# A change to a kernel

A Trainium2 kernel in raw Bass. Each change is traced through the code before it is run; then its result is given, and at the end why.

## The inputs

From the reference program:

~~~python
kernel_name = 'mk_xattn_ffn_d2_seqx_r4_0bff32'
~~~

The reference program's inputs, by name, type and shape:

~~~text
x: float32 [8, 512, 256]
ctx_2048: float32 [8, 1024, 512]
mask_BxS2_ik0: int32 [8, 1024]
L0_xattn_Wq: float32 [256, 1024]
L0_xattn_Wkv: float32 [512, 2048]
L0_xattn_null_kv: float32 [2, 64]
L0_xattn_Wout: float32 [1024, 256]
L0_xattn_ln_scale: float32 [256]
L0_xattn_ln_bias: float32 [256]
L0_ffn_w_gate: float32 [1024, 256]
L0_ffn_w_up: float32 [1024, 256]
L0_ffn_w_down: float32 [256, 1024]
L1_xattn_b: float32 [1]
L1_ffn_w1: float32 [256, 1024]
L1_ffn_b1: float32 [1024]
L1_ffn_w2: float32 [1024, 256]
L1_ffn_b2: float32 [256]
~~~

## The kernel

This version passes the check below. Parts that the changes do not touch are left out, as marked.

~~~python
from contextlib import ExitStack
import numpy as np
import concourse.bass as bass
from concourse import mybir
from concourse.alu_op_type import AluOpType as ALU
F32 = mybir.dt.float32
F32R = mybir.dt.float32r
BF16 = mybir.dt.bfloat16
I32 = mybir.dt.int32
ACT = mybir.ActivationFunctionType
AX_X = mybir.AxisListType.X
P = 128
D = 256
DC = D // P
S = 512
QT = S // P
M = 1024
MT = M // P
C = 512
CC = C // P
SLOT = 1024
HALF = S // 2
def identity(nc, pool, ident, sem):
    nc.gpsimd.memset(ident[:, :], 0.0).then_inc(sem, 1)
    pool.wait_ge(sem, 1)
    nc.gpsimd.affine_select(out=ident[:, :], in_=ident[:, :], compare_op=ALU.not_equal, fill=1.0,
                            base=0, pattern=[[-1, P]], channel_multiplier=1).then_inc(sem, 1)
def alone(eng):
    eng.nop(nofuse=True)
def cross_attention_16(nc, batches, x, ctx, Wq, Wkv, null_kv, Wout, ln_scale, ln_bias, x1):
    HEADS, DH = 16, 64
    INNER = HEADS * DH
    PAIRS = HEADS // 2
# ... lines 34 to 44 stand in the diff
    assert PER_QUAD % 2 == 0 and PER_BATCH % 2 == 0
    class At:
        def __init__(self, b, q, odd, last_quad, final):
            self.b, self.q, self.odd, self.final = b, q, odd, final
            self.last_quad, self.last = last_quad, last_quad and odd == 1
            self.more = not (self.last and final)
            self.par = odd
            self.names = ((LAST if self.more else FINAL) if self.last else ODD) if odd else EVEN
        def even(self):
            return At(self.b, self.q, 0, self.last_quad, self.final)
        def next_quad(self):
            return (0 if self.last_quad else self.q + 1), self.b * QUADS + (self.q + 1)
        def slot(self, name):
# ... lines 58 to 67 stand in the diff
            return self.b * (PAIRS * STEPS) + self.q * (2 * STEPS) + (self.odd * STEPS + s)
        def half(self, h):
            return self.b * (PAIRS * 2) + self.q * 4 + (2 * self.odd + h)
        def bank0(self, s):
            return self.b * BANK0 + self.q * (2 * STEPS + 4) + (self.odd * (STEPS + 2) + s + 1)
        def bank0_norm(self, h):
            return self.b * BANK0 + self.q * (2 * STEPS + 4) + (self.odd * (STEPS + 2) + STEPS + 1 + h)
    def odd_offset(odd):
        return len(EVEN) if odd else 0
    def head_slot(name):
        n = HEAD.index(name)
        return n % 2, n // 2
    def all_pairs(eng, body):
        def quad(b, q, last_quad, final):
            body(At(b, q, 0, last_quad, final))
            body(At(b, q, 1, last_quad, final))
        def batch(b, first, final):
            if first:
                quad(b, 0, False, final)
            with eng.Fori(1 if first else 0, QUADS - 1) as q:
                quad(b, q, False, final)
            quad(b, QUADS - 1, True, final)
        batch(0, True, False)
# ... lines 91 to 94 left out
    with ExitStack() as es:
# ... lines 96 to 111 left out
        ctx_in = [sb(f"ctx_in{i}", [P, 2, C]) for i in range(2)]
        cT = [sb(f"cT{i}", [P, CC, M], F32R) for i in "hl"]
        x_in, xn = sb("x_in", [P, QT, D]), sb("xn", [P, QT, D])
        xT = [sb(f"xT{i}", [P, DC, S], F32R) for i in "hl"]
        stats, mv, rstd = ([sb(f"{n}{i}", [P, QT, w]) for i in "xy"] for n, w in (("stats", 6), ("mv", 2), ("rstd", 1)))
        k_raw, q_raw = sb("k_raw", [P, M]), sb("q_raw", [P, 2, S])
        kst = [[sb(f"kst{i}{e}", [P, M], F32R) for e in range(2)] for i in range(2)]
        qs = [[sb(f"qs{i}{w}", [P, 2, S], F32R) for w in "hl"] for i in range(2)]
# ... lines 120 to 131 left out
        oT = sb("oT", [P, PAIRS, S])
# ... lines 133 to 135 left out
        slot = [es.enter_context(nc.psum_tensor(f"a_slot{i}", [P, SLOT], F32)) for i in range(2)]
# ... lines 137 to 143 left out
        slot_full, slot_free = [sem(f"slot_full{i}") for i in range(2)], [sem(f"slot_free{i}") for i in range(2)]
        tb_full, tb_free = [sem(f"tb_full{i}") for i in range(2)], [sem(f"tb_free{i}") for i in range(2)]
# ... lines 146 to 162 left out
        def _(sp):
# ... lines 164 to 171 left out
            def load_context(b, g):
                if not (isinstance(b, int) and b == 0 and g < 2):
# ... lines 174 to 186 left out
            def residual(b):
                if not (isinstance(b, int) and b == 0):
# ... lines 189 to 200 left out
            def body(at):
                if not (at.last_quad and at.final):
                    nq, quad = at.next_quad()
                    if at.last_quad and not at.odd:
# ... lines 205 to 208 left out
                    load_kq(at.pair(2), nq * (2 * P) + at.odd * P)
                    if not at.odd:
# ... lines 211 to 221 left out
        def _(pool):
# ... lines 223 to 243 left out
            def split_kq(pair, par, k_slot, q_slot):
                pool.wait_ge(slot_free[k_slot[0]], k_slot[1] + 1)
                alone(pool)
                for e in range(2):
                    nc.gpsimd.tensor_scalar(kst[par][e][:, :], k_raw[:, :], 1.0, 0.0, ALU.mult, ALU.add
                                            ).then_inc(k_hi, 1)
                pool.wait_ge(slot_free[q_slot[0]], q_slot[1] + 1)
                alone(pool)
                split(q_raw[:, :, :], [t[:, :, :] for t in qs[par]], q_split, pair * 2)
# ... lines 253 to 270 left out
            split_kq(0, 0, head_slot("K1'"), head_slot("Q'"))
            split_weights_kq(1)
            def body(at):
                if at.last and at.more:
                    root(0, at.b + 1)
                if at.more:
                    split_kq(at.pair(1), 1 - at.par, at.slot("K1'"), at.slot("Q'"))
                if not (at.last_quad and at.final):
                    split_weights_kq(at.pair(2))
                    if not at.odd:
                        i, n = at.slot("V1")
# ... lines 282 to 288 left out
        def _(pe):
            def acquire(where):
                i, n = where
                pe.wait_ge(slot_free[i], n)
# ... lines 293 to 319 left out
            def queries(where, pair):
                pe.wait_ge(wq_split, pair * 2 + 2)
                out = acquire(where)
                for e in range(2):
                    for c in range(DC):
                        both = [w[:, c * 2 + e, :, :].rearrange("p r d -> p (r d)") for w in wq]
                        mm = three(out[:, e * S:(e + 1) * S], both, [t[:, c, :] for t in xT], c == 0, c == DC - 1)
                mm.then_inc(slot_full[where[0]], 1)
            def values(where, quad, i):
                if i == 0:
                    pe.wait_ge(wv_split, quad * 2 + 2)
                out = acquire(where)
                for t in range(4):
                    m = (4 * i + t) * P
                    for c in range(CC):
                        mm = three(out[:, t * 256:(t + 1) * 256], [a[:, c, m:m + P] for a in cT],
                                   [w[:, c, :] for w in wv], c == 0, c == CC - 1)
                mm.then_inc(slot_full[where[0]], 1)
            def null_scores(where, b):
                pe.wait_ge(slot_free[where[0]], where[1] + 1)
# ... lines 340 to 344 left out
                mm.then_inc(tb_full[0], 1)
            def scores(where, pair, par, s):
                t, e = s // 2, s % 2
                if s == 0:
                    pe.wait_ge(k_lo, pair * 2 + 2)
                    pe.wait_ge(q_split, pair * 2 + 2)
                out = acquire(where)
                for n in range(2):
                    for w in range(2):
                        mm = nc.tensor.matmul(out[:, n * 512:(n + 1) * 512], qs[par][w][:, e, t * P:(t + 1) * P],
                                              kst[par][e][:, n * 512:(n + 1) * 512], start=(w == 0), stop=(w == 1))
                mm.then_inc(slot_full[where[0]], 1)
            def transposes(at, s):
                i, n = at.score_slot(s)
                pe.wait_ge(slot_free[i], n + 1)
                for k in range(2):
                    pe.wait_ge(tb_free[k], at.bank0(s) if k == 0 else at.step(s))
                    for j in range(4):
                        m = (4 * k + j) * P
                        mm = nc.tensor.transpose(tb[k][:, j * P:(j + 1) * P], p[s % 2][:, m:m + P], ident[:, :])
                    mm.then_inc(tb_full[k], 1)
            def weighted_values(at, h, quarter):
                if quarter == 0:
                    pe.wait_ge(tb_free[0], at.bank0(4 * h + 3) + 1)
                    pe.wait_ge(tb_free[1], at.step(4 * h + 3) + 1)
                    if h == 0:
                        at_even = at.even()
                        for name in ("V0", "V1"):
                            i, n = at_even.slot(name)
                            pe.wait_ge(slot_free[i], n + 1)
                    pe.wait_ge(norm_done, at.half(0))
                for k in range(2 * quarter, 2 * quarter + 2):
                    for e in range(2):
                        col = at.odd * P + e * DH
                        mm = nc.tensor.matmul(pv[h][e * DH:(e + 1) * DH, 0:HALF], v[:, k, col:col + DH], pt[h][:, e, k, :],
                                              start=(k == 0), stop=(k == MT - 1))
                if quarter == 3:
                    mm.then_inc(pv_done, 1)
            def spread_norms(at, h):
                pe.wait_ge(r_done, at.half(h) * 3 + 3)
                pe.wait_ge(tb_free[0], at.bank0_norm(h))
                out = tb[0][:, :].rearrange("p (w q) -> p w q", w=2)
                for w in range(2):
                    for t in range(2):
                        src = rmat[:, h, w, 2 * t:2 * t + 2, :].rearrange("p e d -> p (e d)")
                        mm = nc.tensor.transpose(out[:, w, t * P:(t + 1) * P], src, ident[:, :])
                mm.then_inc(tb_full[0], 1)
            def output(at):
                where = at.slot("OUT")
                out = acquire(where)
                pe.wait_ge(norm_done, at.half(2))
                for t in range(QT):
                    for j in range(PAIRS):
                        mm = nc.tensor.matmul(out[:, t * D:(t + 1) * D], oT[:, j, t * P:(t + 1) * P], wout[:, j, :],
                                              start=(j == 0), stop=(j == PAIRS - 1))
                mm.then_inc(slot_full[where[0]], 1)
            pe.wait_ge(ident_done, 2)
            for g in range(4):
                context_slot(head_slot(f"C{g}"), 0, g)
            x_slot(head_slot("X"), 0)
            for n in range(2):
                keys(head_slot(f"K{n}'"), 0, n)
            queries(head_slot("Q'"), 0)
# ... lines 408 to 419 stand in the diff
                        if s == 4:
# ... lines 421 to 436 stand in the diff
                spread_norms(at, 0)
                for quarter in range(4):
                    weighted_values(at, 1, quarter)
# ... lines 440 to 450 stand in the diff
            def filled(where):
                i, n = where
                act.wait_ge(slot_full[i], n + 1)
                return slot[i]
            def copy_k(where, pair, n):
                src = filled(where)
                if n == 0:
                    act.wait_ge(k_lo, pair * 2)
                    act.wait_ge(k_hi, pair * 2)
                nc.scalar.copy(k_raw[:, n * 512:(n + 1) * 512], src[:, 0:512]).then_inc(slot_free[where[0]], 1)
            def copy_q(where, pair):
                src = filled(where)
                act.wait_ge(q_split, pair * 2)
                nc.scalar.copy(q_raw[:, :, :], src[:, :].rearrange("p (e m) -> p e m", e=2)
                               ).then_inc(slot_free[where[0]], 1)
            def exponent(where, step, s):
                act.wait_ge(bias_done, step + 1)
                src = filled(where)
                nc.scalar.activation(p[s % 2][:, :], src[:, :], ACT.Exp, bias=bias[:, s:s + 1], scale=SCALE,
                                     accum_out=dsum[:, s:s + 1]).then_inc(slot_free[where[0]], 1)
            def store_turned(at, s):
                act.wait_ge(tb_full[0], at.bank0(s) + 1)
                h, t, e = s // 4, (s // 2) % 2, s % 2
                nc.scalar.copy(pt[h][:, e, 0:4, t * P:(t + 1) * P],
                               tb[0][:, :].rearrange("p (k q) -> p k q", k=4)).then_inc(tb_free[0], 1)
            def null_exponent(at, h):
                act.wait_ge(z_done, at.half(h) + 1)
                nc.scalar.activation(p0[:, 4 * h:4 * h + 4], zb[:, 4 * h:4 * h + 4], ACT.Exp).then_inc(p0_done, 1)
            def copy_norm(at, h):
                act.wait_ge(tb_full[0], at.bank0_norm(h) + 1)
                act.wait_ge(norm_done, at.half(h))
                nc.scalar.copy(rb[:, :, :], tb[0][:, :].rearrange("p (w q) -> p w q", w=2)).then_inc(tb_free[0], 1)
            def copy_hi(where, dst, c):
                src = filled(where)[:, :].rearrange("p (c m) -> p c m", c=c)
                nc.scalar.copy(dst, src).then_inc(hi_done, 1)
            for g in range(4):
                copy_hi(head_slot(f"C{g}"), cT[0][:, :, g * 256:(g + 1) * 256], CC)
            copy_hi(head_slot("X"), xT[0][:, :, :], DC)
            for n in range(2):
                copy_k(head_slot(f"K{n}'"), 0, n)
            copy_q(head_slot("Q'"), 0)
            exponent(head_slot("S0'"), 0, 0)
# ... lines 493 to 500 stand in the diff
                        if s == 4:
# ... lines 502 to 517 stand in the diff
                            nc.scalar.copy(v[:, 4 * i:4 * i + 4, :],
                                           filled(where)[:, :].rearrange("p (t n) -> p t n", t=4)
                                           ).then_inc(slot_free[where[0]], 1)
                    if s == 4:
# ... lines 522 to 531 stand in the diff
                    if at.more:
                        exponent(at.slot("S0'"), at.step(8), 0)
            all_pairs(act, body)
        @block.vector
        def _(dve):
            def filled(where):
                i, n = where
                dve.wait_ge(slot_full[i], n + 1)
                return slot[i]
            def maximum(where, step, s, par):
                src = filled(where)
                nc.vector.tensor_reduce(negmax[:, s:s + 1], src[:, :], AX_X, ALU.max, negate=True
                                        ).then_inc(max_done, 1)
                dve.wait_ge(max_done, step + 1)
                nc.vector.tensor_scalar(bias[:, s:s + 1], negmax[:, s:s + 1], SCALE, neg_null[par][:, s:s + 1],
                                        ALU.mult, ALU.min).then_inc(bias_done, 1)
            def store_turned(at, s):
                dve.wait_ge(tb_full[1], at.step(s) + 1)
                h, t, e = s // 4, (s // 2) % 2, s % 2
                nc.vector.tensor_copy(pt[h][:, e, 4:8, t * P:(t + 1) * P],
                                      tb[1][:, :].rearrange("p (k q) -> p k q", k=4)).then_inc(tb_free[1], 1)
            def key_lo(pair, par, e):
                dve.wait_ge(k_hi, pair * 2 + e + 1)
                own, other = slice(e * DH, (e + 1) * DH), slice((1 - e) * DH, (2 - e) * DH)
                nc.vector.tensor_tensor(kst[par][e][other, :], k_raw[own, :], kst[par][e][own, :].bitcast(F32),
                                        ALU.subtract).then_inc(k_lo, 1)
            def null_scores(b):
                fills = b * BANK0
                dve.wait_ge(tb_full[0], fills + 1)
# ... lines 561 to 563 left out
            def null_of_pair(pair_in_batch, pair, par):
                nc.vector.tensor_copy(neg_null[par][:, :].rearrange("p (t e) -> p t e", e=2),
                                      null_all[:, :, bass.ds(pair_in_batch * 2, 2)]).then_inc(null_ready, 1)
                dve.wait_ge(null_ready, pair + 1)
            def null_shift(at, h):
                c = slice(4 * h, 4 * h + 4)
                dve.wait_ge(bias_done, at.step(4 * h + 3) + 1)
                nc.vector.tensor_tensor(zb[:, c], bias[:, c], neg_null[at.par][:, c], ALU.subtract).then_inc(z_done, 1)
            def denominators(at, h):
# ... lines 573 to 575 left out
                i, k = at.score_slot(4 * h + 3)
                dve.wait_ge(slot_free[i], k + 1)
# ... lines 578 to 587 left out
            def normalise(at, h):
                n = at.half(h)
                dve.wait_ge(pv_done, n + 1)
                dve.wait_ge(tb_free[0], at.bank0_norm(h) + 1)
                nc.vector.tensor_tensor(tmp[:, :], pv[h][:, 0:HALF], rb[:, 0, :], ALU.mult).then_inc(tmp_done, 1)
                dve.wait_ge(tmp_done, n + 1)
                dst = oT[:, :, h * HALF:(h + 1) * HALF]
                dst = dst[:, at.q * 2 + at.odd, :] if isinstance(at.q, int) else \
                    dst[:, bass.ds(at.q * 2 + at.odd, 1), :].rearrange("p o n -> p (o n)")
                nc.vector.scalar_tensor_tensor(out=dst, in0=rb[:, 1, :], scalar=null_v[:, 0:1], in1=tmp[:, :],
                                               op0=ALU.mult, op1=ALU.add).then_inc(norm_done, 1)
# ... lines 599 to 611 left out
            def normalise_x(b):
                dve.wait_ge(rstd_done[0], b * 2 + 2)
                if not (isinstance(b, int) and b <= 1):
# ... lines 615 to 619 left out
            def write_lo(where, b, g):
                parts = [t[:, :, g * 256:(g + 1) * 256] for t in cT] if g < 4 else [t[:, :, :] for t in xT]
                src = filled(where)[:, :].rearrange("p (c m) -> p c m", c=CC if g < 4 else DC)
                dve.wait_ge(hi_done, b * 5 + (g + 1))
                nc.vector.tensor_tensor(parts[1], src, parts[0].bitcast(F32), ALU.subtract
                                        ).then_inc(slot_free[where[0]], 1)
            def normalise_y(at):
                i, n = at.slot("OUT")
                dve.wait_ge(slot_free[i], n + 1)
# ... lines 629 to 631 left out
                    ins = nc.vector.tensor_scalar(yn[:, t, :], yn[:, t, :], mv[1][:, t, 0:1], rstd[1][:, t, :],
                                                  ALU.subtract, ALU.mult)
                ins.then_inc(yn_done, 1)
            dve.wait_ge(const_loaded, 7 * 16)
            nc.vector.tensor_tensor(wq_null.rearrange("p c (h d) -> p (c h) d", h=HEADS),
                                    wq_all.rearrange("p c (h d) -> p (c h) d", h=HEADS),
                                    null_k[:, :].unsqueeze(1).to_broadcast([P, DC * HEADS, DH]), ALU.mult
                                    ).then_inc(null_done, 1)
            dve.wait_ge(null_done, 1)
            nc.vector.tensor_reduce(wn_raw[:, :, :].rearrange("p c h -> p (c h)"),
                                    wq_null.rearrange("p c (h d) -> p (c h) d", h=HEADS), AX_X, ALU.add
                                    ).then_inc(null_done, 1)
            dve.wait_ge(null_done, 2)
            nc.vector.tensor_copy(wn[0][:, :, :], wn_raw[:, :, :]).then_inc(null_done, 1)
            dve.wait_ge(null_done, 3)
            nc.vector.tensor_tensor(wn[1][:, :, :], wn_raw[:, :, :], wn[0][:, :, :].bitcast(F32), ALU.subtract
                                    ).then_inc(null_done, 1)
            x_statistics(0)
            normalise_x(0)
            for g in range(5):
                write_lo(head_slot(f"C{g}" if g < 4 else "X"), 0, g)
            for e in range(2):
# ... lines 654 to 678 stand in the diff
                            null_of_pair(at.q * 2 + (at.odd + 1), nxt, 1 - at.par)
                    if s == 5:
                        denominators(at, 0)
                    if s == 6:
# ... lines 683 to 701 stand in the diff
    F = 1024
    FC = F // P
    ROUND = 1.5 * 2.0 ** 23
    TAIL = 3
    with ExitStack() as es:
        def sb(name, shape, dt=F32):
            return es.enter_context(nc.sbuf_tensor("b_" + name, shape, dt))
        def sem(name):
            return es.enter_context(nc.semaphore("b_" + name))
        ident, identb, ones = sb("ident", [P, P]), sb("identb", [P, P], BF16), sb("ones", [P, P])
        raw = [sb(f"raw{i}", [P, 2048]) for i in range(3)]
        wsum, wmean, wscale = sb("wsum", [P, 3]), sb("wmean", [P, 3]), sb("wscale", [P, 3])
        wq = [sb(f"wq{i}", [P, 2048], BF16) for i in range(3)]
        wT = [sb(f"wT{i}", [P, 2048], BF16) for i in range(3)]
        x_in = [sb(f"x_in{i}", [P, QT, D]) for i in range(2)]
        xn, xr = sb("xn", [P, QT, D]), sb("xr", [P, QT, D])
        xq, xqT = sb("xq", [P, QT, D], BF16), sb("xqT", [P, QT, D], BF16)
        stats, mv, rstd, half = sb("stats", [P, QT, 6]), sb("mv", [P, QT, 2]), sb("rstd", [P, QT, 1]), sb("half", [P, QT, 1])
        xmax, xinv, xs = sb("xmax", [P, QT]), sb("xinv", [P, QT]), sb("xs", [P, QT])
        gscale, uscale = sb("gscale", [P, QT]), sb("uscale", [P, QT])
        sg = [sb(f"sg{i}", [P, F]) for i in range(2)]
        h = [sb(f"h{i}", [P, F]) for i in range(2)]
# ... lines 724 to 831 left out
        def _(act):
            for i, (rows, cols) in enumerate(BLOCKS):
                for part in range(2):
                    act.wait_ge(wT_full, 2 * i + part + 1)
                    nc.scalar.copy(wT[i][:, part * F:(part + 1) * F], hT[:, :]).then_inc(wT_done, 1)
            with act.Fori(0, batches // 2) as k:
                for i in range(2):
                    b = k * 2 + i
                    act.wait_ge(xT_full, b + 1)
                    nc.scalar.copy(xqT[:, :, :].rearrange("p t d -> p (t d)"), xT[:, :]).then_inc(xqT_done, 1)
                    for n in range(QT + 2):
# ... lines 843 to 851 left out
                        if n >= 2:
                            m = n - 2
                            act.wait_ge(hT_full, b * QT + (m + 1))
                            nc.scalar.copy(hqT[m % 2][:, :], hT[:, :]).then_inc(hqT_done, 1)
# ... lines 856 to 955 left out
def cross_attention_8(nc, batches, x2, ctx, mask, b_logit, x3):
    HEADS, DH = 8, 32
    GH = 4
    GROUPS = HEADS // GH
    GD = GH * DH
    STEPS = QT * GH
    US = STEPS // 2
    AHEAD = 2
    OPEN = ["K0'", "K1'", "K2'", "K3'", "Q0'", "Q1'", "S0'", "S1'"]
    EXTRA = {5: "K0'", 7: "K1'", 9: "K2'", 11: "K3'", 12: "Q0'", 13: "Q1'"}
    FILLS = []
    for s in range(STEPS):
        FILLS += [f"S{s + AHEAD}" if s + AHEAD < STEPS else f"S{s + AHEAD - STEPS}'"]
        FILLS += [EXTRA[s]] if s in EXTRA else []
    FINAL = [f"S{s}" for s in range(AHEAD, STEPS)]
    assert len(OPEN) % 2 == 0 and len(FILLS) % 2 == 0
    BIG = 3e38
    class Group:
        def __init__(self, b, g, first, last):
# ... lines 975 to 979 left out
            self.fills = FINAL if self.last else FILLS
        def slot(self, name):
            n = len(OPEN) + self.fills.index(name)
            return n % 2, self.index * (len(FILLS) // 2) + n // 2
        def score_slot(self, s):
            if s >= STEPS:
                return self.slot(f"S{s - STEPS}'")
            if s >= AHEAD:
                return self.slot(f"S{s}")
            n = len(OPEN) - AHEAD + s
            return n % 2, self.index * (len(FILLS) // 2) + n // 2
        def step(self, s):
            return self.index * STEPS + s
# ... lines 993 to 1017 left out
    def wait(eng, semaphore, value):
        if not isinstance(value, int) or value > 0:
            eng.wait_ge(semaphore, value)
    with ExitStack() as es:
# ... lines 1022 to 1035 left out
        qT = [sb(f"qT{g}", [P, GH, S], F32R) for g in range(GROUPS)]
# ... lines 1037 to 1042 left out
        slot = [es.enter_context(nc.psum_tensor(f"c_slot{i}", [P, SLOT], F32)) for i in range(2)]
# ... lines 1044 to 1047 left out
        slot_full, slot_free = [sem(f"slot_full{i}") for i in range(2)], [sem(f"slot_free{i}") for i in range(2)]
        tb_full, tb_free = [sem(f"tb_full{i}") for i in range(2)], [sem(f"tb_free{i}") for i in range(2)]
# ... lines 1050 to 1152 left out
        def _(pe):
            def acquire(where):
                wait(pe, slot_free[where[0]], where[1])
# ... lines 1156 to 1173 left out
            def scores(where, g, s, operands=()):
                for i, n in operands:
                    pe.wait_ge(slot_free[i], n + 1)
                out = acquire(where)
                t, e = s // GH, s % GH
                for n in range(2):
                    mm = nc.tensor.matmul(out[:, n * 512:(n + 1) * 512], qT[g][:, e, t * P:(t + 1) * P],
                                          kT[g][:, e, n * 512:(n + 1) * 512], start=True, stop=True)
                mm.then_inc(slot_full[where[0]], 1)
            def transposes(gr, s):
                pe.wait_ge(exp_done, gr.step(s) + 1)
                for k in range(2):
                    wait(pe, tb_free[k], gr.step(s))
                    for j in range(4):
                        m = (4 * k + j) * P
                        mm = nc.tensor.transpose(tb[k][:, j * P:(j + 1) * P], p[s % 2][:, m:m + P], ident[:, :])
                    mm.then_inc(tb_full[k], 1)
            def weighted_values(b, g, h, unit, k):
                if k == 0:
                    for i in range(2):
                        pe.wait_ge(tb_free[i], unit * US + US)
                    pe.wait_ge(v_loaded[g], b * 16 + 16)
                    wait(pe, scaled, unit - 1)
                for e in range(GH):
                    mm = nc.tensor.matmul(pv[h][e * DH:(e + 1) * DH, 0, :], v[g][:, k, e * DH:(e + 1) * DH],
                                          pt[h][:, e, k, :], start=(k == 0), stop=(k == MT - 1))
                if k == MT - 1:
                    mm.then_inc(pv_done, 1)
# ... lines 1202 to 1209 left out
            for two in range(2):
                turn_queries(open_slot(f"Q{two}'"), 0, two)
            scores(open_slot("S0'"), 0, 0, [open_slot(n) for n in OPEN[:-AHEAD]])
            scores(open_slot("S1'"), 0, 1)
            def body(gr):
                for s in range(STEPS):
                    h = s // US
                    if s + AHEAD < STEPS:
                        scores(gr.score_slot(s + AHEAD), gr.g, s + AHEAD)
                    elif not gr.last:
                        operands = [gr.slot(n) for n in EXTRA.values()] if s + AHEAD == STEPS else []
                        scores(gr.score_slot(s + AHEAD), gr.next_g, s + AHEAD - STEPS, operands)
# ... lines 1222 to 1225 left out
                    if gr.unit_before(h):
                        weighted_values(*gr.unit_before(h), s % US)
# ... lines 1228 to 1233 left out
            for k in range(MT):
                weighted_values(end.b, end.g, 1, end.unit(1), k)
            turn_back(end.b, end.g, 1, end.unit(1))
        @block.scalar
        def _(act):
            def copy_out(where, dst, n):
                act.wait_ge(slot_full[where[0]], where[1] + 1)
                nc.scalar.copy(dst, slot[where[0]][:, 0:n].bitcast(F32R)).then_inc(slot_free[where[0]], 1)
            def exponent(where, index, g, s):
                act.wait_ge(slot_free[where[0]], where[1] + 1)
                wait(act, tb_full[1], index * STEPS + (s - 1))
                if s % US == 0:
                    wait(act, rden_done, index * 2 + (s // US - 3))
                nc.scalar.activation(p[s % 2][:, :], masked[s % 2][:, :], ACT.Exp, bias=shift[:, s % 4:s % 4 + 1],
                                     scale=-1.0, accum_out=dsum[:, g, s // GH, s % GH:s % GH + 1]
                                     ).then_inc(exp_done, 1)
            def store_turned(gr, s):
                act.wait_ge(tb_full[0], gr.step(s) + 1)
                t = (s // GH) % 2
                nc.scalar.copy(pt[s // US][:, s % GH, 0:4, t * P:(t + 1) * P],
                               tb[0][:, :].rearrange("p (k q) -> p k q", k=4)).then_inc(tb_free[0], 1)
            def copy_sums(b, g, h, unit):
                act.wait_ge(pv_done, unit + 1)
                wait(act, pv_turned, unit)
                nc.scalar.copy(pvs[:, :], pv[h][:, 0, :]).then_inc(pv_copied, 1)
            def copy_operand(where, name, g):
# ... lines 1260 to 1262 left out
                else:
                    copy_out(where, qT[g][:, 2 * n:2 * n + 2, :].rearrange("p e q -> p (e q)"), 2 * S)
            for name in OPEN[:-AHEAD]:
                copy_operand(open_slot(name), name, 0)
            exponent(open_slot("S0'"), 0, 0, 0)
            def body(gr):
                for s in range(STEPS):
                    if s + 1 < STEPS:
                        exponent(gr.score_slot(s + 1), gr.index, gr.g, s + 1)
                    elif not gr.last:
                        exponent(gr.score_slot(s + 1), gr.index + 1, gr.next_g, 0)
# ... lines 1274 to 1277 left out
                    store_turned(gr, s)
# ... lines 1279 to 1283 left out
        def _(dve):
# ... lines 1285 to 1311 left out
            def minimum(where, index, s):
                dve.wait_ge(slot_full[where[0]], where[1] + 1)
                wait(dve, exp_done, index * STEPS + (s - 1))
                alone(dve)
                nc.vector.tensor_tensor_reduce(masked[s % 2][:, :], slot[where[0]][:, :], penalty[:, :], 1.0, BIG,
                                               ALU.add, ALU.min, shift[:, s % 4:s % 4 + 1]
                                               ).then_inc(slot_free[where[0]], 1)
            def store_turned(gr, s):
                dve.wait_ge(tb_full[1], gr.step(s) + 1)
                t = (s // GH) % 2
                nc.vector.tensor_copy(pt[s // US][:, s % GH, 4:8, t * P:(t + 1) * P],
                                      tb[1][:, :].rearrange("p (k q) -> p k q", k=4)).then_inc(tb_free[1], 1)
# ... lines 1324 to 1344 left out
            minimum(open_slot("S0'"), 0, 0)
            minimum(open_slot("S1'"), 0, 1)
            def body(gr):
                for s in range(STEPS):
                    if s + AHEAD < STEPS:
                        minimum(gr.score_slot(s + AHEAD), gr.index, s + AHEAD)
                    elif not gr.last:
                        if s + AHEAD == STEPS and gr.next_g == 0:
                            i, n = gr.score_slot(STEPS - 1)
                            dve.wait_ge(slot_free[i], n + 1)
                            make_penalty(gr.next_b)
                        minimum(gr.score_slot(s + AHEAD), gr.index + 1, s + AHEAD - STEPS)
                    store_turned(gr, s)
# ... lines 1358 to 1368 left out
def gelu_ffn(nc, batches, x3, w1, b1, w2, b2, out):
# ... lines 1370 to 1377 left out
    with ExitStack() as es:
# ... lines 1379 to 1390 left out
        xT = [sb(f"xT{i}", [P, DC, S], F32R) for i in "hl"]
        h = [sb(f"h{i}", [P, S]) for i in range(2)]
        hs = [sb(f"hs{i}", [P, FC, S], F32R) for i in "hl"]
        x_psum = es.enter_context(nc.psum_tensor("d_px", [P, DC * S], F32))
        h_psum = [es.enter_context(nc.psum_tensor(f"d_ph{i}", [P, S], F32)) for i in range(2)]
        y_psum = [es.enter_context(nc.psum_tensor(f"d_py{i}", [P, S], F32)) for i in range(2)]
# ... lines 1397 to 1497 left out
        def _(act):
            def x_high(b):
                act.wait_ge(x_turned, b + 1)
                nc.scalar.copy(xT[0][:, :, :], x_psum[:, :].rearrange("p (c m) -> p c m", c=DC)).then_inc(x_hi, 1)
# ... lines 1502 to 1514 left out
        def _(dve):
# ... lines 1516 to 1525 left out
            def normalise(b, i):
                dve.wait_ge(rstd_done, b + 1)
                for t in range(QT):
                    ins = nc.vector.tensor_scalar(xn[:, t, :], x_in[i][:, t, :], mv[:, t, 0:1], rstd[:, t, :],
                                                  ALU.subtract, ALU.mult)
                ins.then_inc(xn_done, 1)
# ... lines 1532 to 1536 left out
            normalise(0, 0)
# ... lines 1538 to 1542 left out
            def body(k, i, last, final):
                b = k * 2 + i
                for m in range(FC):
# ... lines 1546 to 1548 left out
                    if not last:
                        if m == 0:
                            statistics(b + 1, 1 - i, k + (i + 1))
                        if m == 3:
                            normalise(b + 1, 1 - i)
# ... lines 1554 to 1563 left out
def two_layers(nc, batches, x, ctx, mask, Wq, Wkv, null_kv, Wout, ln_scale, ln_bias, w_gate, w_up, w_down,
               b_logit, w1, b1, w2, b2, out):
    x1, x2, x3 = (nc.dram_tensor(n, (batches, S, D), F32, kind="Internal").ap() for n in ("x1", "x2", "x3"))
# ... lines 1567 to 1586 left out
~~~

## The check

Each version is built for the chip and then run in the instruction-level simulator with its race detector on. The run must end, and the outputs must be finite and agree with the reference within bounds. A version can fail by a data race, a semaphore race, a deadlock, NaN or inf, wrong values, a read of memory that it has not written, or a refusal by the build. The simulator fills memory that was never written with NaN and refuses most reads of bytes that still belong to an earlier tile. The race detector takes semaphore waits and drains, with what follows from them, as order. Queue order serves between TensorE's matmuls and transposes, except in the row-tile case below; on another engine it does not order a compute instruction's write after an earlier compute instruction's read, whatever the distance. It also counts as data races, when nothing orders them, two engines on one PSUM bank and 32-partition quadrant, reads included; two matmuls from different row tiles of one tiling mode into one bank and quadrant; and two Pool instructions in which different Q7 cores both read or both write the same 16 partitions, the cores being counted from each operand's start partition. A wait on an engine's compute instruction covers its earlier compute instructions. Most reads of SBUF or PSUM bytes last written under another tensor's name are refused, padding included.

## Change 1, to the kernel above

~~~diff
--- before.py
+++ after.py
@@ -34,11 +34,11 @@
     QUADS = PAIRS // 2
     STEPS = 8
     SCALE = DH ** -0.5
-    EVEN = ["S1", "K0'", "S2", "K1'", "S3", "Q'", "S4", "V0", "V1", "S5", "S6", "S7", "S0'"]
-    ODD = ["S1", "K0'", "S2", "K1'", "S3", "Q'", "S4", "S5", "S6", "S7", "S0'"]
-    LAST = ["S1", "C0", "S2", "C1", "S3", "C2", "S4", "C3", "S5", "X", "S6", "K0'", "S7", "K1'", "Q'", "OUT", "S0'"]
-    FINAL = [n for n in LAST if n[0] == "S" and n != "S0'"] + ["OUT"]
-    HEAD = ["C0", "C1", "C2", "C3", "X", "K0'", "K1'", "Q'", "S0'"]
+    EVEN = ["S2", "K0'", "S3", "K1'", "S4", "Q'", "S5", "V0", "V1", "S6", "S7", "S0'", "S1'"]
+    ODD = ["S2", "K0'", "S3", "K1'", "S4", "Q'", "S5", "S6", "S7", "S0'", "S1'"]
+    LAST = ["S2", "C0", "S3", "C1", "S4", "C2", "S5", "C3", "S6", "X", "S7", "K0'", "K1'", "Q'", "OUT", "S0'", "S1'"]
+    FINAL = [n for n in LAST if n[0] == "S" and n[-1] != "'"] + ["OUT"]
+    HEAD = ["C0", "C1", "C2", "C3", "X", "K0'", "K1'", "Q'", "S0'", "S1'"]
     BANK0 = PAIRS * (STEPS + 2) + 1
     PER_QUAD = len(EVEN) + len(ODD)
     PER_BATCH = (QUADS - 1) * PER_QUAD + len(EVEN) + len(LAST)
@@ -58,10 +58,12 @@
             n = len(HEAD) + odd_offset(self.odd) + self.names.index(name)
             return n % 2, self.b * (PER_BATCH // 2) + self.q * (PER_QUAD // 2) + n // 2
         def score_slot(self, s):
-            if s in (0, 8):
-                n = len(HEAD) + odd_offset(self.odd) - 1 + (len(self.names) if s == 8 else 0)
-                return n % 2, self.b * (PER_BATCH // 2) + self.q * (PER_QUAD // 2) + n // 2
-            return self.slot(f"S{s}")
+            if 2 <= s < 8:
+                return self.slot(f"S{s}")
+            if s >= 8:
+                return self.slot(f"S{s - 8}'")
+            n = len(HEAD) + odd_offset(self.odd) - 2 + s
+            return n % 2, self.b * (PER_BATCH // 2) + self.q * (PER_QUAD // 2) + n // 2
         def pair(self, plus=0):
             return self.b * PAIRS + self.q * 2 + (self.odd + plus)
         def step(self, s):
@@ -408,12 +410,18 @@
             pe.wait_ge(const_loaded, 7 * 16)
             pe.wait_ge(null_done, 4)
             null_scores(head_slot("X"), 0)
-            scores(head_slot("S0'"), 0, 0, 0)
+            for s in range(2):
+                scores(head_slot(f"S{s}'"), 0, 0, s)
             def body(at):
                 nxt = at.pair(1)
                 for s in range(STEPS):
-                    if s < 7:
-                        scores(at.slot(f"S{s + 1}"), None, at.par, s + 1)
+                    if s < 6:
+                        scores(at.slot(f"S{s + 2}"), None, at.par, s + 2)
+                    elif not at.last:
+                        scores(at.slot(f"S{s - 6}'"), nxt, 1 - at.par, s - 6)
+                    transposes(at, s)
+                    if s >= 4:
+                        weighted_values(at, 0, s - 4)
                     if at.last and at.more:
                         if s < 4:
                             context_slot(at.slot(f"C{s}"), at.b + 1, s)
@@ -421,16 +429,13 @@
                             x_slot(at.slot("X"), at.b + 1)
                         if s in (5, 6):
                             keys(at.slot(f"K{s - 5}'"), nxt, s - 5)
+                        if s == 7:
+                            queries(at.slot("Q'"), nxt)
                     elif at.more:
                         if s < 2:
                             keys(at.slot(f"K{s}'"), nxt, s)
                         if s == 2:
                             queries(at.slot("Q'"), nxt)
-                    if s >= 4:
-                        weighted_values(at, 0, s - 4)
-                    transposes(at, s)
-                    if s == 7 and not at.last:
-                        scores(at.slot("S0'"), nxt, 1 - at.par, 0)
                     if s == 3 and not at.odd:
                         for i in range(2):
                             values(at.slot(f"V{i}"), at.b * QUADS + at.q, i)
@@ -440,11 +445,11 @@
                 spread_norms(at, 1)
                 if at.last:
                     if at.more:
-                        queries(at.slot("Q'"), nxt)
                         null_scores(at.slot("X"), at.b + 1)
                     output(at)
                     if at.more:
-                        scores(at.slot("S0'"), nxt, 1 - at.par, 0)
+                        for s in range(2):
+                            scores(at.slot(f"S{s}'"), nxt, 1 - at.par, s)
             all_pairs(pe, body)
         @block.scalar
         def _(act):
@@ -493,8 +498,9 @@
             def body(at):
                 nxt = at.pair(1)
                 for s in range(STEPS):
-                    if s < 7:
-                        exponent(at.slot(f"S{s + 1}"), at.step(s + 1), s + 1)
+                    if s < 7 or not at.last:
+                        exponent(at.score_slot(s + 1), at.step(s + 1), (s + 1) % STEPS)
+                    store_turned(at, s)
                     if at.last and at.more:
                         if s < 4:
                             copy_hi(at.slot(f"C{s}"), cT[0][:, :, s * 256:(s + 1) * 256], CC)
@@ -502,16 +508,13 @@
                             copy_hi(at.slot("X"), xT[0][:, :, :], DC)
                         if s in (5, 6):
                             copy_k(at.slot(f"K{s - 5}'"), nxt, s - 5)
+                        if s == 7:
+                            copy_q(at.slot("Q'"), nxt)
                     elif at.more:
                         if s < 2:
                             copy_k(at.slot(f"K{s}'"), nxt, s)
                         if s == 2:
                             copy_q(at.slot("Q'"), nxt)
-                    store_turned(at, s)
-                    if s == 7:
-                        copy_norm(at, 0)
-                        if not at.last:
-                            exponent(at.slot("S0'"), at.step(8), 0)
                     if s == 3 and not at.odd:
                         for i in range(2):
                             where = at.slot(f"V{i}")
@@ -522,10 +525,9 @@
                         null_exponent(at, 0)
                     if s == 6:
                         null_exponent(at, 1)
-                copy_norm(at, 1)
+                for h in range(2):
+                    copy_norm(at, h)
                 if at.last:
-                    if at.more:
-                        copy_q(at.slot("Q'"), nxt)
                     where = at.slot("OUT")
                     nc.scalar.copy(yn[:, :, :], filled(where)[:, :].rearrange("p (t d) -> p t d", t=QT)
                                    ).then_inc(slot_free[where[0]], 1)
@@ -654,25 +656,25 @@
                 key_lo(0, 0, e)
             null_scores(0)
             null_of_pair(0, 0, 0)
-            maximum(head_slot("S0'"), 0, 0, 0)
+            for s in range(2):
+                maximum(head_slot(f"S{s}'"), s, s, 0)
             def body(at):
                 nxt = at.pair(1)
                 for s in range(STEPS):
-                    if s < 7:
-                        maximum(at.slot(f"S{s + 1}"), at.step(s + 1), s + 1, at.par)
-                    if at.last and at.more:
-                        if s < 4:
-                            write_lo(at.slot(f"C{s}"), at.b + 1, s)
-                        if s == 4:
-                            write_lo(at.slot("X"), at.b + 1, 4)
+                    if s < 6:
+                        maximum(at.slot(f"S{s + 2}"), at.step(s + 2), s + 2, at.par)
+                    elif not at.last:
+                        maximum(at.slot(f"S{s - 6}'"), at.step(s + 2), s - 6, 1 - at.par)
                     store_turned(at, s)
                     if at.last and at.more:
+                        if s < 5:
+                            write_lo(at.slot(f"C{s}" if s < 4 else "X"), at.b + 1, s)
                         if s == 0:
                             x_statistics(at.b + 1)
                         if s == 2:
                             normalise_x(at.b + 1)
-                    if s in (4, 5) and not at.last:
-                        key_lo(nxt, 1 - at.par, s - 4)
+                    if s in (3, 4) and not at.last:
+                        key_lo(nxt, 1 - at.par, s - 3)
                     if s == 3:
                         null_shift(at, 0)
                         if not at.last:
@@ -683,19 +685,18 @@
                         repeat_norms(at, 0)
                         null_shift(at, 1)
                     if s == 7:
-                        if not at.last:
-                            maximum(at.slot("S0'"), at.step(8), 0, 1 - at.par)
                         denominators(at, 1)
                         repeat_norms(at, 1)
-                        normalise(at, 0)
-                normalise(at, 1)
+                for h in range(2):
+                    normalise(at, h)
                 if at.last:
                     if at.more:
                         for e in range(2):
                             key_lo(nxt, 1 - at.par, e)
                         null_scores(at.b + 1)
                         null_of_pair(0, nxt, 1 - at.par)
-                        maximum(at.slot("S0'"), at.step(8), 0, 1 - at.par)
+                        for s in range(2):
+                            maximum(at.slot(f"S{s}'"), at.step(8 + s), s, 1 - at.par)
                     normalise_y(at)
             all_pairs(dve, body)
 def ternary_ffn(nc, batches, x1, w_gate, w_up, w_down, x2):
~~~

### Trace

1. The hunks in order.
 - Lists: S1 leaves the fill lists, S1' joins them, HEAD gains S1'. Touches the numbering on slot[0], slot[1].
 - `score_slot`: new index for s = 0, 1, 8, 9.
 - PE prologue and body: scores run two steps ahead; `transposes(at, s)` now follows the scores and precedes keys, queries, context. Touches slot_full, tb_full, p.
 - PE tail: Q' moves to s == 7, two scores after OUT.
 - ACT: `exponent` stays one step ahead; `store_turned` moves before the copies; `copy_norm(at, 0)` moves after the loop. Touches p, dsum, rb, q_raw.
 - DVE: `maximum` two steps ahead, `write_lo` after `store_turned`, `key_lo` at s = 3, 4, `normalise(at, 0)` after the loop. Touches negmax, bias, kst, oT.

2. Do the slot numbers still match the fill order? HEAD has 10, EVEN 13, ODD 11, LAST 17 entries. PER_QUAD = 24, PER_BATCH = 3*24 + 13 + 17 = 102, both even, so the asserts hold. For an even pair `score_slot(0)` gives 10 - 2 + 0 = 8, and HEAD's S0' has index 8: slot 0, use 4. For the odd pair 10 + 13 - 2 = 21, and EVEN's S0' is 10 + 11 = 21. For batch 1 it gives 8 + 102 = 110; LAST's S0' is 10 + 72 + 13 + 15 = 110. The numbers agree.

3. Does PE issue fills in list order? Even pair: s=0 S2, K0'; s=1 S3, K1'; s=2 S4, Q'; s=3 S5, V0, V1; s=4 S6; s=5 S7; s=6 S0'; s=7 S1'. That is EVEN. LAST: S2 C0, S3 C1, S4 C2, S5 C3, S6 X, S7 K0', K1', Q', then OUT, S0', S1'. It matches; FINAL is S2..S7, OUT.

4. Can PE hang at s=6 on `k_lo`, `pair * 2 + 2`? DVE runs `key_lo` at s = 3, 4 and waits `k_hi`; Pool raises that once K1' is freed, and Q' is freed by ACT's `copy_q` at s=2. None of these needs PE beyond s=2 for pair data. No cycle in the printed lines; Pool's weight waits stand in omitted lines.

5. Are bias and dsum columns 0 and 1 overwritten too early? `maximum` for S0' writes bias[:, 0:1] at DVE s=6. `null_shift(at, 0)` read it at s=3; its z_done releases ACT's `null_exponent(at, 0)`. The wait for that in `denominators` falls in omitted lines 573-575, so DVE's own order there cannot be read. The dsum write by exponent S0' waits `bias_done, step + 1`, whose tensor_scalar follows `denominators(at, 0)` of s=5 on DVE. A wait on an engine's compute instruction covers its earlier compute instructions, which closes dsum column 0.

6. Who keeps ACT from overwriting p while PE still reads it? `exponent` writes all 1024 columns of p[s % 2]. `transposes(at, s)` reads p[s % 2] twice: k=0 columns 0-511, ending in `tb_full[0]`; k=1 columns 512-1023, ending in `tb_full[1]`. ACT's `store_turned` waits only `tb_full[0]`, so it covers the k=0 half and nothing of k=1.

7. What covered the k=1 half before? In the old body, iteration s issued scores S(s+1) after transposes(s-1) of the previous iteration. `exponent(s+1)` waits slot_full of S(s+1) through `filled(where)`, and a wait on a PE instruction covers PE's earlier ones, hence transposes(s-1), both halves.

8. What covers it now? Scores S(s+1) are issued in iteration s-1 by `scores(at.slot(f"S{s + 2}"), ...)`, ahead of `transposes(at, s)` in that same iteration. So slot_full of S(s+1) covers transposes up to s-2 only. The other wait, `bias_done, step + 1`: DVE's `maximum` for s+1 is also issued in iteration s-1, before `store_turned(at, s)`, which holds DVE's wait on `tb_full[1]`. It therefore covers only step s-2 as well. Both waits slipped by one step, while ACT's lead stayed at one.

9. Do other ACT waits happen to fill the gap? Run the first even pair.
 - exponent(2) at s=1 needs transposes(0): `copy_k` at s=0 waits slot_full of K0', issued after transposes(0). Covered.
 - exponent(3) at s=2: `copy_k` of K1' covers transposes(1).
 - exponent(4) at s=3: `copy_q` covers transposes(2).
 - exponent(5) at s=4: the V0 and V1 copies wait fills issued after transposes(3). Covered.
 - exponent(6) at s=5 needs transposes(4), p[0]. At s=4 ACT ran exponent(5), `store_turned(at, 4)` (tb_full[0] only) and `null_exponent(at, 0)`, whose `z_done` comes from DVE's s=3. slot_full of S6 comes from PE iteration 4 before transposes(4). bias_done for step 6 comes from DVE iteration 4 before its `store_turned(at, 4)`. Nothing covers the k=1 reads of p[0][:, 512:1024].

10. Might an indirect path close step 9? S6's fill waits `slot_free`, tied to earlier uses of its slot, and the scores wait is placed on PE before transposes(4). Any path to a completion of transposes(4), k=1, must start from PE work or a tb_full[1] wait after it; ACT consumes none before exponent(6). The path is absent.

11. Other trips: exponent(7) at s=6 needs transposes(5), k=1, and has the same hole. In a non-last odd pair, s=3 has no V copy, so exponent(5) is open too. exponent S0' at s=7 is covered by `null_exponent(at, 1)`, whose z_done follows DVE's `store_turned(at, 6)`. For contrast, `cross_attention_8`, with AHEAD = 2, carries `wait(act, tb_full[1], index * STEPS + (s - 1))` in its exponent; this kernel's exponent carries no such wait.

12. Engines are unsynchronized except through semaphores, as the Trainium skill's overview says, so PE's reads and ACT's write are unordered however late the write usually is.

13. Remaining moves. `copy_norm(at, 1)` waits `norm_done, at.half(1)`, met by DVE's `normalise(at, 0)`, which needs `copy_norm(at, 0)` first; the order agrees. weighted_values(at, 0, 0) after transposes(4) waits tb_free for step 3, beside slot_free of V0 and V1 and `norm_done, at.half(0)`. Q' at s=7 of LAST is copied by ACT at s=7. OUT comes after both normalises. New accesses use existing shapes and legal operands.

14. Weighing: numbering and progress hold on the printed lines. The missing order between PE's second transposes half and ACT's exponent two steps later exists in every pair, first at exponent(6) of the first pair, and does not depend on timing for a detector that follows waits. The forecast is a data race on p.

Verdict before the run: it fails with a data race (chance of passing: 4 in 100).

### Result

The version deadlocked.

~~~text
DeadlockException: Deadlock detected!
simulate(): machine quiescent with 48 timeline(s) still parked — deadlock:
  core 0 I-1243: parked on SemWait { wait: SyncWait { sync_type: semaphore, id: 115, ant_name: Some("a_slot_free0"), wait_mode: sem_ge_imm, wait_value: Some(9), wait_reg: None }, receive_overhead_ns: 29 }
  core 0 I-1260: parked on Dev
~~~

## Trying a fix

The printed message shows a wait for `a_slot_free0` to reach 9 and is cut after the second entry. In the first even pair S5, V0, V1 are fills 16, 17, 18, so V1's `acquire` needs 9 frees on slot 0, the ninth being S5's by `exponent` of step 5. ACT makes that call at s=4, but already at s=3 its copy loop waits for V1 to be full. PE and ACT wait on each other. The change to EVEN put S5 two fills before V1. The V copies must follow exponent(5), yet precede `store_turned(at, 4)`, since PE needs V0's free for S6 before transposes(4). Steps 8 and 9 also hold: `exponent` needs `tb_full[1]` at its step minus one, which in the body is `at.step(s)`.

~~~diff
--- before.py
+++ after.py
@@ -500,5 +500,12 @@
                 for s in range(STEPS):
                     if s < 7 or not at.last:
+                        act.wait_ge(tb_full[1], at.step(s))
                         exponent(at.score_slot(s + 1), at.step(s + 1), (s + 1) % STEPS)
+                    if s == 4 and not at.odd:
+                        for i in range(2):
+                            where = at.slot(f"V{i}")
+                            nc.scalar.copy(v[:, 4 * i:4 * i + 4, :],
+                                           filled(where)[:, :].rearrange("p (t n) -> p t n", t=4)
+                                           ).then_inc(slot_free[where[0]], 1)
                     store_turned(at, s)
                     if at.last and at.more:
@@ -516,10 +523,4 @@
                         if s == 2:
                             copy_q(at.slot("Q'"), nxt)
-                    if s == 3 and not at.odd:
-                        for i in range(2):
-                            where = at.slot(f"V{i}")
-                            nc.scalar.copy(v[:, 4 * i:4 * i + 4, :],
-                                           filled(where)[:, :].rearrange("p (t n) -> p t n", t=4)
-                                           ).then_inc(slot_free[where[0]], 1)
                     if s == 4:
                         null_exponent(at, 0)
~~~

S5 is now freed before ACT asks for V1, and both V slots are freed before ACT needs transposes(4), so S6 and S7 can follow. The added wait covers the second half of p and asks only for transposes(s-1), which PE reaches without exponent(s+1). The remaining risk is a same-engine write after read on `bias`: `null_shift` reads columns that `maximum` rewrites, and the wait between them likely stands in left-out lines. A pass is the likelier outcome. Chance of passing: 80 in 100.

The patched version passed the check.

The run confirms that the moved V copies end the deadlock; it tested the `tb_full[1]` wait only together with them, and the patched version was not run on a chip. The patch cures the cycle and keeps scores two steps ahead. "The V copies must follow exponent(5)" holds only for V1, and "precede `store_turned(at, 4)`" only for V0, whose copy gives up its place at s=3. The forecast on `bias` looked for its wait in left-out lines, but that wait is printed: in `maximum`, `dve.wait_ge(max_done, step + 1)` stands between the `tensor_reduce`, which follows `null_shift` on DVE, and the write of `bias`, so it covers the earlier read.

## Why change 1 failed

The rule is in `acquire`: a slot's next fill waits until its previous fill has been freed, so the engine that frees the earlier fill must do so before it waits for the later one. Before the change V1 was fill 17 and waited for S4, fill 15, which ACT's exponent(4) freed at s=3 ahead of the V copies. A chip would hang too; the Trainium skill's debugging page lists unsatisfiable semaphore waits as a cause.

The trace in hindsight. Step 3 listed "s=3 S5, V0, V1" and asked only whether the order matched EVEN, never who frees the slot V1 takes. Step 4 tested one wait, `k_lo`, for a hang; its "No cycle in the printed lines" is false, since PE's V1 acquire and ACT's V1 copy are both printed. Step 9 then let "the V0 and V1 copies" finish before exponent(5), on which V1's fill itself depends. Step 14's "progress hold" rested on that. Step 5's "DVE's own order there cannot be read" is also false: the `max_done` wait in `maximum` orders the write of `bias` after `null_shift`, without the omitted lines.

The race on p in steps 6 to 11 is sound for exponent(6) and exponent(7) of non-last pairs, but no run shows it. The patched version closes it with `act.wait_ge(tb_full[1], at.step(s))`. Step 14's "every pair" is false: in a LAST pair with `at.more`, ACT's X and K0' copies cover transposes(4) and (5).

To carry over. When a fill list shared by two alternating slots is reordered, compute for each fill which earlier fill it must see freed, and check that the freeing engine does so before any wait of its own that needs the new fill or work issued behind it, directly or through another engine.
